# Placement of the second layer's vector range-reduction step relative to the interleaved attention work in the expert loop

A Trainium2 kernel in raw Bass, reviewed for correctness before it was run.

## The reference

~~~python
import numpy as np
import jax
import jax.numpy as jnp
def _softmax(x, axis=-1):
    return jax.nn.softmax(x, axis=axis)
def _gelu(x):
    return jax.nn.gelu(x, approximate=True)
def _silu(x):
    return jax.nn.silu(x)
def _sigmoid(x):
    return jax.nn.sigmoid(x)
def _layernorm(x, axis=-1, eps=1e-05):
    m = jnp.mean(x, axis=axis, keepdims=True)
    v = jnp.var(x, axis=axis, keepdims=True)
    return (x - m) / jnp.sqrt(v + eps)
def _scatter_add(tgt, idx, src, axis=0):
    return tgt.at[idx].add(src)
def _segment_sum(src, seg, n):
    return jax.ops.segment_sum(src, seg, n)
kernel_name = 'mk_recurrent_d2_jaxref_r8_4f5700'
def setup_inputs(seed: int=0):
    np.random.seed(seed)
    _w = jnp.asarray
    def _L0_attn_setup():
        import jax, jax.numpy as jnp
        import numpy as np
        H = 4
        DK = 128
        DV = 32
        LOW_RANK = 16
        GATE_NORM = 16.0
        CHUNK = 64
        EPS = 1e-05
        def _gla_chunk(q, k, v, gk):
            B, T, _, _ = q.shape
            NC, C = (T // CHUNK, CHUNK)
            scale = DK ** (-0.5)
            def chunks(a):
                return a.reshape(B, NC, C, H, a.shape[-1]).transpose(1, 0, 3, 2, 4)
            qc, kc, vc, gc = (chunks(q), chunks(k), chunks(v), chunks(gk))
            G = jnp.cumsum(gc, axis=-2)
            qg = qc * jnp.exp(G) * scale
            k_intra = kc * jnp.exp(-G)
            kg = kc * jnp.exp(G[..., -1:, :] - G)
            g_last = jnp.exp(G[..., -1, :])
            A = jnp.einsum('nbhik,nbhjk->nbhij', qg, k_intra)
            A = jnp.where(jnp.tril(jnp.ones((C, C), bool)), A, 0.0)
            o_intra = jnp.einsum('nbhij,nbhjv->nbhiv', A, vc)
            def step(S, inp):
                qg_, kg_, v_, gl_, oi_ = inp
                o = oi_ + jnp.einsum('bhck,bhkv->bhcv', qg_, S)
                S = S * gl_[..., :, None] + jnp.einsum('bhck,bhcv->bhkv', kg_, v_)
                return (S, o)
            S0 = jnp.zeros((B, H, DK, DV), q.dtype)
            _, o = jax.lax.scan(step, S0, (qg, kg, vc, g_last, o_intra))
            return o.transpose(1, 0, 3, 2, 4).reshape(B, T, H, DV)
        key = jax.random.key(seed)
        ks = jax.random.split(key, 10)
        Dm = 128
        Kd, Vd = (H * DK, H * DV)
        def lin(k, fan_in, fan_out):
            return jax.random.normal(k, (fan_in, fan_out), jnp.float32) * fan_in ** (-0.5)
        return {'x': jax.random.normal(ks[0], (4, 256, Dm), jnp.float32), 'Wq': lin(ks[1], Dm, Kd), 'Wk': lin(ks[2], Dm, Kd), 'Wv': lin(ks[3], Dm, Vd), 'Wg': lin(ks[4], Dm, Vd), 'Wgk1': lin(ks[5], Dm, LOW_RANK), 'Wgk2': lin(ks[6], LOW_RANK, Kd), 'bgk2': jnp.zeros((Kd,), jnp.float32), 'Wo': lin(ks[7], Vd, Dm), 'gnw': jnp.ones((DV,), jnp.float32)}
    _L0_attn_in = _L0_attn_setup()
    def _L0_ffn_setup():
        import jax, jax.numpy as jnp
        import numpy as np
        TOP_K = 2
        EPS = 1e-09
        key = jax.random.key(seed)
        ks = jax.random.split(key, 6)
        B, T, D, H, E = (4, 256, 128, 256, 8)
        x = jax.random.normal(ks[0], (B, T, D), dtype=jnp.float32)
        Wg = jax.random.normal(ks[1], (E, D), dtype=jnp.float32) * 0.02
        W1 = jax.random.normal(ks[2], (E, 2 * H, D), dtype=jnp.float32) * 0.02
        b1 = jax.random.normal(ks[3], (E, 2 * H), dtype=jnp.float32) * 0.02
        Wo = jax.random.normal(ks[4], (D, H), dtype=jnp.float32) * 0.02
        bo = jax.random.normal(ks[5], (D,), dtype=jnp.float32) * 0.02
        return {'x': x, 'Wg': Wg, 'W1': W1, 'b1': b1, 'Wo': Wo, 'bo': bo}
    _L0_ffn_in = _L0_ffn_setup()
    def _L1_attn_setup():
        import jax, jax.numpy as jnp
        import numpy as np
        N_HEAD = 16
        key = jax.random.key(seed)
        k1, k2, k3 = jax.random.split(key, 3)
        B, T, C = (4, 256, 128)
        x = jax.random.normal(k1, (B, T, C), dtype=jnp.float32)
        w_qkv = jax.random.normal(k2, (C, 3 * C), dtype=jnp.float32) * (1.0 / np.sqrt(C))
        w_proj = jax.random.normal(k3, (C, C), dtype=jnp.float32) * (1.0 / np.sqrt(C))
        return {'x': x, 'w_qkv': w_qkv, 'w_proj': w_proj}
    _L1_attn_in = _L1_attn_setup()
    def _L1_ffn_setup():
        import jax, jax.numpy as jnp
        import numpy as np
        TOPK = 2
        EPS = 1e-06
        key = jax.random.key(seed)
        ks = jax.random.split(key, 8)
        b, t, d, h, n = (2, 128, 128, 256, 16)
        x = jax.random.normal(ks[0], (b, t, d), dtype=jnp.float32)
        router_w = jax.random.normal(ks[1], (n, d), dtype=jnp.float32) * (1.0 / np.sqrt(d))
        router_bias = jnp.zeros((n,), dtype=jnp.float32)
        bank_mag = jax.random.normal(ks[2], (n, d, h), dtype=jnp.float32) * (1.0 / np.sqrt(d))
        bank_freq = jax.random.uniform(ks[3], (n, d, h), dtype=jnp.float32, minval=0.5, maxval=2.0) * (1.0 / np.sqrt(d))
        bank_phase = jax.random.uniform(ks[4], (n, h), dtype=jnp.float32, minval=-0.3, maxval=0.3)
        bank_down = jax.random.normal(ks[5], (n, h, d), dtype=jnp.float32) * (1.0 / np.sqrt(h))
        norm_w = jnp.ones((d,), dtype=jnp.float32)
        return {'x': x, 'router_w': router_w, 'router_bias': router_bias, 'bank_mag': bank_mag, 'bank_freq': bank_freq, 'bank_phase': bank_phase, 'bank_down': bank_down, 'norm_w': norm_w}
    _L1_ffn_in = _L1_ffn_setup()
    _d = {'L0_attn_x': _L0_attn_in['x'], 'L0_attn_Wq': _L0_attn_in['Wq'], 'L0_attn_Wk': _L0_attn_in['Wk'], 'L0_attn_Wv': _L0_attn_in['Wv'], 'L0_attn_Wg': _L0_attn_in['Wg'], 'L0_attn_Wgk1': _L0_attn_in['Wgk1'], 'L0_attn_Wgk2': _L0_attn_in['Wgk2'], 'L0_attn_bgk2': _L0_attn_in['bgk2'], 'L0_attn_Wo': _L0_attn_in['Wo'], 'L0_attn_gnw': _L0_attn_in['gnw'], 'L0_ffn_Wg': _L0_ffn_in['Wg'], 'L0_ffn_W1': _L0_ffn_in['W1'], 'L0_ffn_b1': _L0_ffn_in['b1'], 'L0_ffn_Wo': _L0_ffn_in['Wo'], 'L0_ffn_bo': _L0_ffn_in['bo'], 'L1_attn_w_qkv': _L1_attn_in['w_qkv'], 'L1_attn_w_proj': _L1_attn_in['w_proj'], 'L1_ffn_router_w': _L1_ffn_in['router_w'], 'L1_ffn_router_bias': _L1_ffn_in['router_bias'], 'L1_ffn_bank_mag': _L1_ffn_in['bank_mag'], 'L1_ffn_bank_freq': _L1_ffn_in['bank_freq'], 'L1_ffn_bank_phase': _L1_ffn_in['bank_phase'], 'L1_ffn_bank_down': _L1_ffn_in['bank_down'], 'L1_ffn_norm_w': _L1_ffn_in['norm_w']}
    _x0 = _d['L0_attn_x']
    _d['L0_attn_x'] = jax.random.normal(jax.random.fold_in(jax.random.key(seed), 1), (16, 256, 128), dtype=_x0.dtype)
    del _x0
    return _d
def reference(L0_attn_x, L0_attn_Wq, L0_attn_Wk, L0_attn_Wv, L0_attn_Wg, L0_attn_Wgk1, L0_attn_Wgk2, L0_attn_bgk2, L0_attn_Wo, L0_attn_gnw, L0_ffn_Wg, L0_ffn_W1, L0_ffn_b1, L0_ffn_Wo, L0_ffn_bo, L1_attn_w_qkv, L1_attn_w_proj, L1_ffn_router_w, L1_ffn_router_bias, L1_ffn_bank_mag, L1_ffn_bank_freq, L1_ffn_bank_phase, L1_ffn_bank_down, L1_ffn_norm_w):
    def _L0_attn_ref(x, Wq, Wk, Wv, Wg, Wgk1, Wgk2, bgk2, Wo, gnw):
        import jax, jax.numpy as jnp
        import numpy as np
        H = 4
        DK = 128
        DV = 32
        LOW_RANK = 16
        GATE_NORM = 16.0
        CHUNK = 64
        EPS = 1e-05
        def _gla_chunk(q, k, v, gk):
            B, T, _, _ = q.shape
            NC, C = (T // CHUNK, CHUNK)
            scale = DK ** (-0.5)
            def chunks(a):
                return a.reshape(B, NC, C, H, a.shape[-1]).transpose(1, 0, 3, 2, 4)
            qc, kc, vc, gc = (chunks(q), chunks(k), chunks(v), chunks(gk))
            G = jnp.cumsum(gc, axis=-2)
            qg = qc * jnp.exp(G) * scale
            k_intra = kc * jnp.exp(-G)
            kg = kc * jnp.exp(G[..., -1:, :] - G)
            g_last = jnp.exp(G[..., -1, :])
            A = jnp.einsum('nbhik,nbhjk->nbhij', qg, k_intra)
            A = jnp.where(jnp.tril(jnp.ones((C, C), bool)), A, 0.0)
            o_intra = jnp.einsum('nbhij,nbhjv->nbhiv', A, vc)
            def step(S, inp):
                qg_, kg_, v_, gl_, oi_ = inp
                o = oi_ + jnp.einsum('bhck,bhkv->bhcv', qg_, S)
                S = S * gl_[..., :, None] + jnp.einsum('bhck,bhcv->bhkv', kg_, v_)
                return (S, o)
            S0 = jnp.zeros((B, H, DK, DV), q.dtype)
            _, o = jax.lax.scan(step, S0, (qg, kg, vc, g_last, o_intra))
            return o.transpose(1, 0, 3, 2, 4).reshape(B, T, H, DV)
        B, T, Dm = x.shape
        q = (x @ Wq).reshape(B, T, H, DK)
        k = (x @ Wk).reshape(B, T, H, DK)
        v = (x @ Wv).reshape(B, T, H, DV)
        gk = jax.nn.log_sigmoid(x @ Wgk1 @ Wgk2 + bgk2) / GATE_NORM
        gk = gk.reshape(B, T, H, DK)
        o = _gla_chunk(q, k, v, gk)
        g = (x @ Wg).reshape(B, T, H, DV)
        o = o * jax.lax.rsqrt(jnp.mean(o * o, axis=-1, keepdims=True) + EPS) * gnw
        o = o * (g * jax.nn.sigmoid(g))
        return o.reshape(B, T, H * DV) @ Wo
    def _L0_ffn_ref(x, Wg, W1, b1, Wo, bo):
        import jax, jax.numpy as jnp
        import numpy as np
        TOP_K = 2
        EPS = 1e-09
        E = Wg.shape[0]
        gate_logits = jnp.einsum('btd,ed->bte', x, Wg)
        gate_scores = jax.nn.softmax(gate_logits, axis=-1)
        topk_val, topk_idx = jax.lax.top_k(gate_scores, TOP_K)
        topk_val = topk_val / (topk_val.sum(axis=-1, keepdims=True) + EPS)
        comb = (jax.nn.one_hot(topk_idx, E, dtype=x.dtype) * topk_val[..., None]).sum(axis=-2)
        out = jnp.zeros_like(x)
        for e in range(E):
            h = jnp.einsum('btd,hd->bth', x, W1[e]) + b1[e]
            a, b = jnp.split(h, 2, axis=-1)
            g = a * jax.nn.sigmoid(b)
            eo = jnp.einsum('bth,dh->btd', g, Wo) + bo
            out = out + eo * comb[..., e:e + 1]
        return out
    def _L1_attn_ref(x, w_qkv, w_proj):
        import jax, jax.numpy as jnp
        import numpy as np
        N_HEAD = 16
        B, T, C = x.shape
        H = N_HEAD
        D = C // H
        qkv = x @ w_qkv
        q, k, v = jnp.split(qkv, 3, axis=-1)
        q = q.reshape(B, T, H, D).transpose(0, 2, 1, 3)
        k = k.reshape(B, T, H, D).transpose(0, 2, 1, 3)
        v = v.reshape(B, T, H, D).transpose(0, 2, 1, 3)
        scale = 1.0 / np.sqrt(D).astype(np.float32)
        att = jnp.einsum('bhqd,bhkd->bhqk', q, k) * scale
        causal = jnp.tril(jnp.ones((T, T), dtype=bool))
        att = jnp.where(causal[None, None], att, jnp.finfo(att.dtype).min)
        att = jax.nn.softmax(att, axis=-1)
        y = jnp.einsum('bhqk,bhkd->bhqd', att, v)
        y = y.transpose(0, 2, 1, 3).reshape(B, T, C)
        return y @ w_proj
    def _L1_ffn_ref(x, router_w, router_bias, bank_mag, bank_freq, bank_phase, bank_down, norm_w):
        import jax, jax.numpy as jnp
        import numpy as np
        TOPK = 2
        EPS = 1e-06
        b, t, d = x.shape
        scores = jnp.einsum('btd,nd->btn', x, router_w) + router_bias
        topv, topi = jax.lax.top_k(scores, TOPK)
        weights = jax.nn.softmax(topv, axis=-1)
        fx = x.reshape(b * t, d)
        mag = jnp.einsum('td,ndh->tnh', fx, bank_mag)
        freq = jnp.einsum('td,ndh->tnh', fx, bank_freq)
        hidden = jnp.tanh(mag) * jnp.cos(jax.nn.softplus(freq) + 0.1 + bank_phase[None, :, :])
        out_all = jnp.einsum('tnh,nhd->tnd', hidden, bank_down)
        ti = topi.reshape(b * t, TOPK)
        sel = jnp.take_along_axis(out_all, ti[:, :, None], axis=1)
        out = jnp.einsum('tkd,tk->td', sel, weights.reshape(b * t, TOPK)).reshape(b, t, d)
        out = out * jax.lax.rsqrt(jnp.mean(out * out, axis=-1, keepdims=True) + EPS) * norm_w
        return out
    x = L0_attn_x
    xn = _layernorm(x, axis=-1)
    s = _L0_attn_ref(xn, L0_attn_Wq, L0_attn_Wk, L0_attn_Wv, L0_attn_Wg, L0_attn_Wgk1, L0_attn_Wgk2, L0_attn_bgk2, L0_attn_Wo, L0_attn_gnw)
    g = _silu(_L0_ffn_ref(xn, L0_ffn_Wg, L0_ffn_W1, L0_ffn_b1, L0_ffn_Wo, L0_ffn_bo))
    x = x + s * g
    xn = _layernorm(x, axis=-1)
    s = _L1_attn_ref(xn, L1_attn_w_qkv, L1_attn_w_proj)
    g = _silu(_L1_ffn_ref(xn, L1_ffn_router_w, L1_ffn_router_bias, L1_ffn_bank_mag, L1_ffn_bank_freq, L1_ffn_bank_phase, L1_ffn_bank_down, L1_ffn_norm_w))
    x = x + s * g
    return x
_drawn_inputs = setup_inputs
def setup_inputs(seed=0):
    import zlib
    import numpy as np
    out = dict(_drawn_inputs(seed))
    spreads = {'L0_attn_bgk2': (0.0, 0.1),
     'L0_attn_gnw': (1.0, 0.2),
     'L1_ffn_router_bias': (0.0, 0.1),
     'L1_ffn_norm_w': (1.0, 0.2)}
    factors = {}
    for name, (base, spread) in spreads.items():
        noise = np.random.default_rng([zlib.crc32(name.encode()), seed]).standard_normal(out[name].shape)
        drawn = base * np.exp(spread * noise) if base else spread * noise
        out[name] = jnp.asarray(drawn.astype(out[name].dtype))
    for name, factor in factors.items():
        out[name] = (out[name] * factor).astype(out[name].dtype)
    return out
~~~

## The kernel before

This version passed the check below.

Parts that the change does not touch are left out, as marked.

~~~python
import concourse.bass as bass
from concourse import mybir
from contextlib import ExitStack
from functools import partial
F32 = mybir.dt.float32
BF16 = mybir.dt.bfloat16
I32 = mybir.dt.int32
ACT = mybir.ActivationFunctionType
ALU = mybir.AluOpType
AX = mybir.AxisListType.X
NT, NB, NG = 32, 16, 8
EXPERTS = (8, 16)
GROUPS = (18, 20)
TWO_PI = 6.2831845
INV2PI = 0.15915494309189535
MAGIC = 12582912.0
EXP_LN, EXP_TANH, TANH_SIN = "natural_log_exp_and_others", "exp_and_others", "silu_and_others"
OUTPUTS_EARLY = 7
S1_ROUNDS = ((0, (0, 1, 2, 3)), (1, (0, 1)), (1, (2, 3)))
S2_ROUNDS = ((0, (0, 1)), (0, (2, 3)), (1, (0, 1, 2, 3)))
class Sig:
    def __init__(self, sem, per):
        self.sem, self.per = sem, per
    def at(self, unit, step=None):
        return self.sem, unit * self.per + (self.per if step is None else step + 1)
class Ring:
    def __init__(self, banks):
        self.banks, self.n, self.until = banks, 0, [()] * len(banks)
    def take(self, *until):
        i = self.n % len(self.banks)
        self.n += 1
        before, self.until[i] = self.until[i], until
        return self.banks[i], before
def bc(ap, axis, shape):
    return ap.unsqueeze(axis).to_broadcast(shape)
def build(nc, A, out):
    with ExitStack() as ctx:
        words = 53208
        arena = ctx.enter_context(nc.sbuf_tensor("arena", [128, words], F32))
        psum = [ctx.enter_context(nc.psum_tensor(f"bank{i}", [128, 512], F32)) for i in range(8)]
        xs = [nc.dram_tensor(f"xs{l}", (G * 512, 129), F32).ap() for l, G in enumerate(GROUPS)]
        ys = [nc.dram_tensor(f"ys{l}", (8192 + 1024, 128), F32).ap() for l in range(2)]
        def sig(name, per=1):
            return Sig(ctx.enter_context(nc.semaphore(name)), per)
        pos = [0]
        def sb(n, dt=F32):
# ... lines 47 to 50 left out
            v = arena[:, o:o + w]
            return v if dt == F32 else v.bitcast(dt)
        x = sb(4096).rearrange("p (t d) -> p t d", t=NT)
        xnf = sb(129 * NT)
# ... lines 55 to 104 left out
        MF = sb(16384, BF16).rearrange("p (z c) -> p z c", z=2)
        rsc1 = pos[0]
        DN = sb(4096)
# ... lines 108 to 126 left out
        QT, KT = ([sb(1024, BF16).rearrange("p (g q) -> p g q", g=4) for _ in range(2)] for _ in range(2))
# ... lines 128 to 130 left out
        PT = [sb(4096).rearrange("p (i g q) -> p i g q", i=4, g=4), sb(2048).rearrange("p (i g q) -> p i g q", i=4, g=4)]
        OT = [sb(512) for _ in range(2)]
# ... lines 133 to 144 left out
        def scratch(l):
            E = EXPERTS[l]
# ... lines 147 to 151 left out
            if l == 0:
                r["onesc"] = osq_all
            return r
        RS = (scratch(0), scratch(1))
        sqb = ((nscr, RS[0]["inc"]), (RS[1]["inc"][:, 0:512], RS[1]["inc"][:, 512:1024]))
# ... lines 157 to 213 left out
        def last_scatter(l, i):
            return rows_moved[i].sem, 64 * l + 64
        def outputs_stored(l, n):
            return 64 * ((0, 9)[l] + n)
        def fetched(l, g):
            return ld_x[g].sem, 16 + 32 * (l + 1)
        SQUARE, VARIANCE, SCALE, TURN, MOVE, LOGITS, CHOOSE = range(7)
        lags = ((1, 2, 3, 3, 4, 4, 5), (0, 1, 2, 2, 2, 3, 3))
        def due(l, stage, g):
            h = g - lags[l][stage]
            return h if 0 <= h < NG else None
        def walk(do):
            def mha(a, b):
                for i in range(a, b):
                    if i % 5 < 3:
                        do["mha1"](i // 5, i % 5)
                    else:
                        do["mha2"](i // 5, i % 5 - 3)
            do["setup"]()
            for g in range(NG + 5):
# ... lines 234 to 260 left out
            do["mha_begin"]()
            for g in range(NG + 5):
                do["join"](0, g)
                if g >= 2:
                    do["norm"](1, g - 2)
                if g >= 5:
                    mha(5 * (g - 5) // 2, 5 * (g - 4) // 2)
                if g >= 2:
                    do["norm_end"](g - 2)
            do["route"](1)
            for t in range(7):
                for e in range(18 * t // 7, 18 * (t + 1) // 7):
                    do["scatter"](1, e, 18)
                    mha(20 + e, 21 + e)
                do["mf"](t)
            do["mf"](7)
            do["ffn1_begin"]()
            done, left = 38, 41
            for g in range(21):
                do["ffn1"](g, 0)
                do["ffn1"](g, 1)
                n = -(-left // (19 - g)) if g < 19 else g - 19
                mha(done, done + (n + 1) // 2)
                do["ffn1"](g, 2)
                mha(done + (n + 1) // 2, done + n)
                done, left = done + n, left - n
            mha(done, 90)
            for g in range(NG + 5):
                do["last_join"](g)
            do["end"]()
        block = ctx.enter_context(nc.Block())
        @block.tensor
        def _(eng):
            rings = [Ring(psum[0:4])]
            o_banks, gate_banks = psum[4:6], psum[6:8]
            def bank(key, *until):
                b, before = rings[0].take(*until)
                for w in before:
                    eng.wait_ge(*w)
                bank_of[key] = b
                return b
            mm = partial(eng.matmul, start=True, stop=True, skip_group_check=True)
            def expert_logits(l, g):
                h, E = due(l, LOGITS, g), EXPERTS[l]
                if h is not None:
                    u = 8 * l + h
                    b = bank(("logits", u), l_moved.at(u))
                    eng.wait_ge(*n_moved.at(u))
                    if h == 0:
                        eng.wait_ge(*ld[f"rw{l}"].at(0))
                    for k in range(4):
# ... lines 312 to 337 left out
            def route(l):
                N, O = 64 * EXPERTS[l], one_hot[:, 0:64 * EXPERTS[l]]
# ... lines 340 to 358 left out
            def gate_out(b):
                G = g1T[b % 2]
# ... lines 361 to 445 left out
            def gla(t, part):
                def at(b):
                    return 0 <= b < NB
                if part == 0:
                    if at(t - 4):
# ... lines 451 to 474 left out
            which = {}
            def turn(l, g):
                xsb = (xsb0, xsb1)[l][g % 2]
                k = bank(("turn", l, g), x_lo[l].at(g))
                eng.wait_ge(ld_rows[g % 2].sem, 16 * ((0, 9)[l] + g // 2 + 1))
                for j in range(4):
# ... lines 481 to 491 left out
            def expert_up(l, g, j):
# ... lines 493 to 509 left out
                for c in range(4):
                    hi, lo = (Wv[:, z, 128 * c:128 * c + 128] for z in range(2))
                    k = bank_of[(("a", "b"), ("mag", "freq"))[l][c // 2], g, j // 2]
                    o = k[:, 256 * (j % 2) + 128 * (c % 2):256 * (j % 2) + 128 * (c % 2) + 128]
                    mm(o, hi, b[:, 0, c4], stop=False)
                    mm(o, hi, b[:, 1, c4], start=False, stop=False)
                    i = mm(o, lo, b[:, 0, c4], start=False, stop=(l == 1))
                    if l == 0:
                        i = mm(o, b1r[:, 128 * c:128 * c + 128], b1s[:, bass.DynSlice(v * 128, 128)], start=False)
# ... lines 519 to 529 left out
            def down1(g):
# ... lines 531 to 534 left out
                for j in range(4):
                    v = which[1, g, j]
                    D = DN[:, bass.DynSlice(v * 256, 256)]
# ... lines 538 to 542 left out
            def ffn0(g, part):
                if part < 2 and g < 18:
                    expert_up(0, g, 2 * part)
                    expert_up(0, g, 2 * part + 1)
                    if part == 1 and g + 1 < 18:
                        turn(0, g + 1)
                        experts_of(0, g + 1)
                if g >= 1 and part == (1 if g == 17 else 2):
                    down0(g - 1)
            def ffn1(g, part):
                if part < 2 and g < 20:
                    expert_up(1, g, 2 * part)
                    expert_up(1, g, 2 * part + 1)
                    if part == 1 and g + 1 < 20:
                        turn(1, g + 1)
                        experts_of(1, g + 1)
                if part == 2 and g >= 1:
# ... lines 560 to 579 left out
            def s1_four(b, n):
                u, gs = S1_ROUNDS[n]
                Q, K = QT[b % 2], KT[b % 2]
# ... lines 583 to 599 left out
            def s2_four(b, n):
                kt_, gs = S2_ROUNDS[n]
                Q, K = QT[b % 2], KT[b % 2]
# ... lines 603 to 617 left out
            def weigh(b, z):
                V = Ve[b % 2]
# ... lines 620 to 652 left out
            def mha1(t, n):
# ... lines 654 to 662 left out
                if n == 1 and 0 <= t - 2 < NB:
                    project1(t - 2)
            def mha2(t, part):
                if part == 0:
                    if t < NB:
                        values1(t)
                    if t + 1 < NB:
                        queries_keys1(t + 1, 0)
                    if t < NB:
                        maxima_turned(t)
                    if 0 <= t - 1 < NB:
                        weigh(t - 1, 0)
                        weigh(t - 1, 1)
                    return
                if t + 1 < NB:
                    queries_keys1(t + 1, 1)
                if 0 <= t - 1 < NB:
                    outputs_turned(t - 1)
            def all_banks():
                r = Ring(psum)
                for i in range(4):
                    r.until[i] = rings[0].until[(rings[0].n + i) % 4]
                r.banks = [rings[0].banks[(rings[0].n + i) % 4] for i in range(4)] + psum[4:8]
                for i in range(2):
                    r.until[4 + i], r.until[6 + i] = (o_y.at(NB - 1, i),), (decay.at(NB - 1, i),)
                rings[0] = r
            def nothing(*_):
                pass
            walk({"setup": nothing, "set_gates": nothing, "set_later": nothing, "norm": norm, "norm_end": norm_end, "gla": gla, "route": route, "scatter": nothing, "w1": nothing,
                  "ffn0_begin": lambda: turn(0, 0), "ffn0": ffn0, "mha_begin": all_banks, "join": nothing, "last_join": nothing, "mha1": mha1, "mha2": mha2,
                  "mf": nothing, "ffn1_begin": lambda: turn(1, 0), "ffn1": ffn1, "end": nothing})
        @block.scalar
        def _(eng):
            loaded = [None]
            def table(name):
                if loaded[0] != name:
                    eng.preload_act_table_set(name)
                    loaded[0] = name
            act = eng.activation
            def norm(l, g):
                h = due(l, SCALE, g)
                if h is not None:
                    u = 8 * l + h
                    k, xo = st[u % (8, 4)[l]], xn[:, 4 * h:4 * h + 4, :]
                    eng.wait_ge(*powed.at(u))
                    for j in range(4):
                        act(xo[:, j], xo[:, j], ACT.Identity, scale=k[:, 8 + j:9 + j]).then_inc(normed.sem, 1)
                h = due(l, SQUARE, g)
                if h is not None:
                    u = 8 * l + h
                    eng.wait_ge(*centred.at(u))
                    if u == 8:
                        eng.wait_ge(*s0_done.at(NB - 1))
                    if h >= 2:
                        eng.wait_ge(*varied.at(u - 2, 0))
                    act(sqb[l][h % 2].rearrange("p (t d) -> p t d", t=4), xn[:, 4 * h:4 * h + 4, :], ACT.Square).then_inc(squared.sem, 1)
# ... lines 719 to 749 left out
            def w1(c):
                b = yb0[c % 2]
                eng.wait_ge(ld_w1[c % 2].sem, 16 * (c // 2 + 1))
                act(W1[:, 0, 512 * c:512 * c + 512], b, ACT.Copy).then_inc(w1_hi.sem, 1)
            def mf(c):
                b = rbuf[c % 2]
                eng.wait_ge(ld_mf[c % 2].sem, 16 * (c // 2 + 1))
# ... lines 757 to 820 left out
            def gla(t, part):
                def at(b):
                    return 0 <= b < NB
                if part == 0:
                    if at(t - 4):
# ... lines 826 to 837 left out
                else:
# ... lines 839 to 842 left out
                    if at(t - 4):
                        attended(t - 4)
            def hi(l, g):
                eng.wait_ge(*turned[l].at(g))
                if g >= 2:
                    eng.wait_ge(*up[l].at(g - 2))
                elif g == 0:
                    eng.wait_ge(*routed[l].at(0))
                act(xTb[g % 2][:, 0, :], bank_of["turn", l, g][:, :], ACT.Copy).then_inc(x_hi[l].sem, 1)
            def gates0(g, p):
                table(EXP_TANH)
# ... lines 854 to 859 left out
            def ffn0(g, part):
                if part < 2 and g < 18:
                    gates0(g, part)
                    if part == 1 and g + 1 < 18:
                        hi(0, g + 1)
            def hidden1(g, p):
                T, U = tb[g % 2], ub[g % 2]
# ... lines 867 to 880 left out
            def softplus1(g):
                U = ub[g % 2]
# ... lines 883 to 887 left out
            def sine1(g):
                U = ub[g % 2]
                table(TANH_SIN)
                eng.wait_ge(*f1_wrap.at(g))
                act(U, U, ACT.Sin, scale=-TWO_PI).then_inc(f1_sin.sem, 1)
            def ffn1(g, part):
                if part < 2 and g < 20:
                    hidden1(g, part)
                if part == 0 and g >= 1:
                    sine1(g - 1)
                if part == 1 and g < 20:
                    if g + 1 < 20:
                        hi(1, g + 1)
                    softplus1(g)
                if part == 2 and g >= 1:
# ... lines 903 to 908 left out
            def join(l, g):
                if g < NG:
                    Y = cbuf[g].rearrange("p (k t d) -> p k t d", k=2, t=4)
# ... lines 912 to 988 left out
            def mha1(t, n):
                if t == 0 and n == 0:
                    heads_hi(0, 0)
                    heads_hi(0, 1)
                if 0 <= t - 1 < NB:
                    exps(t - 1, n)
                if n == 0 and 0 <= t - 2 < NB:
                    heads_moved(t - 2)
                if n == 1 and 0 <= t - 2 < NB:
                    projected(t - 2)
            def mha2(t, part):
                if part == 0:
                    if t < NB:
                        values_moved1(t)
                    if t + 1 < NB:
                        heads_hi(t + 1, 0)
                    if t < NB:
                        maxima_moved(t)
                    if 0 <= t - 1 < NB:
                        weighed_moved(t - 1)
                    return
                if t + 1 < NB:
                    heads_hi(t + 1, 1)
            def nothing(*_):
                pass
            walk({"setup": nothing, "set_gates": nothing, "set_later": nothing, "norm": norm, "norm_end": norm_end, "gla": gla, "route": route, "scatter": nothing, "w1": w1,
                  "ffn0_begin": lambda: hi(0, 0), "ffn0": ffn0, "mha_begin": nothing, "join": join, "last_join": last_join, "mha1": mha1, "mha2": mha2,
                  "mf": mf, "ffn1_begin": lambda: hi(1, 0), "ffn1": ffn1, "end": nothing})
        @block.vector
        def _(eng):
            tt, ts, stt, cp = eng.tensor_tensor, eng.tensor_scalar, eng.scalar_tensor_tensor, eng.tensor_copy
            red = partial(eng.tensor_reduce, axis=AX)
            def setup():
                eng.wait_ge(*ld["cst"].at(0))
                ts(idt, thr, part, None, ALU.add).then_inc(id_table.sem, 1)
            def set_gates():
                eng.wait_ge(*ld["gk2"].at(0))
                cp(Wgk2b[0:82, :], Wgk2[0:82, :]).then_inc(set_dve.sem, 1)
                tt(trib, tri, ones, ALU.subtract).then_inc(set_dve.sem, 1)
                cp(onesb, ones).then_inc(set_dve.sem, 1)
                eng.wait_ge(*set_dve.at(0, 0))
                tt(Wgk2b[64:81, :], Wgk2[64:81, :], Wgk2b[64:81, :], ALU.subtract).then_inc(set_dve.sem, 1)
            def set_later():
                for o, i in ((identb, ident), (negb, negm_c), (negtb, negm_r)):
                    cp(o, i).then_inc(set_dve.sem, 1)
                for g in range(4):
                    ts(selb[:, g, :], ones, picks[:, g:g + 1], None, ALU.mult).then_inc(set_dve.sem, 1)
                eng.wait_ge(*ld["wo"].at(0))
                eng.wait_ge(*ld["gnw"].at(0))
                ts(Wo, Wo, gnw, None, ALU.mult).then_inc(set_dve.sem, 1)
                eng.wait_ge(*ld["b1"].at(0))
                cp(b1r, b1f).then_inc(set_dve.sem, 1)
                for n, c in enumerate(b_part):
# ... lines 1042 to 1075 left out
            def logits_taken(l, g):
                h, E = due(l, CHOOSE, g), EXPERTS[l]
                if h is not None:
                    u, n = 8 * l + h, 4 * E
                    L = RS[l]["cu"][:, n * h:n * h + n]
# ... lines 1081 to 1093 left out
            def choose(l, h):
                E, C, Z = EXPERTS[l], chosen[l], 16 * EXPERTS[l]
# ... lines 1096 to 1127 left out
            def route(l):
                E, R, C = EXPERTS[l], RS[l], routed[l]
                N, sh2 = 64 * E, [128, E, 64]
                O = one_hot[:, 0:N]
# ... lines 1132 to 1185 left out
            def w1(c):
                eng.wait_ge(*w1_hi.at(c))
                tt(W1[:, 1, 512 * c:512 * c + 512], yb0[c % 2], W1[:, 0, 512 * c:512 * c + 512], ALU.subtract).then_inc(w1_lo.sem, 1)
            def mf(c):
                eng.wait_ge(*mf_hi.at(c))
                cs = slice(1024 * c, 1024 * c + 1024)
# ... lines 1192 to 1255 left out
            def gla(t, part):
                def at(b):
                    return 0 <= b < NB
                if part == 0:
                    if at(t - 1):
# ... lines 1261 to 1274 left out
                elif at(t - 1):
                    scaled(t - 1)
            def lo(l, g):
                eng.wait_ge(*x_hi[l].at(g))
                tt(xTb[g % 2][:, 1, :], bank_of["turn", l, g][:, :], xTb[g % 2][:, 0, :], ALU.subtract).then_inc(x_lo[l].sem, 1)
            def hidden0(g, p):
                eng.wait_ge(*f0_tanh.at(g, p))
                if p == 0 and g >= 2:
                    eng.wait_ge(*down[0].at(g - 2))
                elif p == 0:
                    eng.wait_ge(zeroed[0].sem, 16 * 9)
                    eng.wait_ge(zeroed[1].sem, 16 * 10)
                stt(hb[g % 2][:, 512 * p:512 * p + 512], thb[p], 1.0, bank_of["a", g, p][:, :], ALU.add, ALU.mult).then_inc(f0_h.sem, 1)
            def biased0(g):
                y, sh = yb0[g % 2], [128, 4, 128]
                eng.wait_ge(*down[0].at(g))
                if g >= 2:
                    eng.wait_ge(stored_y[g % 2].sem, outputs_stored(0, g // 2))
                else:
                    eng.wait_ge(*w1_lo.at(7))
                    eng.wait_ge(*ld["bo"].at(0))
                tt(y.rearrange("p (j d) -> p j d", j=4), bank_of["down", 0, g][:, :].rearrange("p (j d) -> p j d", j=4), bc(bo_b, 1, sh),
                   ALU.add).then_inc(y_out[0].sem, 1)
            def ffn0(g, part):
                if part < 2 and g < 18:
                    hidden0(g, part)
                    if part == 1 and g + 1 < 18:
                        lo(0, g + 1)
                if part == 2 and g >= 1:
                    biased0(g - 1)
            def wrap1(g):
                U, R = ub[g % 2], rbuf[g % 2]
                eng.wait_ge(*f1_soft.at(g))
                eng.wait_ge(*f1_phase.at(g))
                stt(R, U, INV2PI, R, ALU.mult, ALU.add).then_inc(f1_wrap.sem, 1)
                eng.wait_ge(*f1_wrap.at(g, 0))
                ts(U, R, MAGIC, None, ALU.add).then_inc(f1_wrap.sem, 1)
                eng.wait_ge(*f1_wrap.at(g, 1))
                stt(U, U, MAGIC, R, ALU.subtract, ALU.subtract).then_inc(f1_wrap.sem, 1)
            def relu1(g, p):
                R, cs = rbuf[g % 2], slice(512 * p, 512 * p + 512)
                eng.wait_ge(*f1_act.at(g, 2 * p + 1))
                if p == 0 and g < 2:
                    eng.wait_ge(*mf_lo.at(7))
                elif p == 0:
                    eng.wait_ge(*f1_wrap.at(g - 2))
                ts(R[:, cs], bank_of["freq", g, p][:, :], 0.0, INV2PI, ALU.max, ALU.mult).then_inc(f1_relu.sem, 1)
            def last_product():
                T, U = tb[1], ub[1]
                eng.wait_ge(*f1_h.at(18))
                eng.wait_ge(*f1_sin.at(19))
                tt(T, T, U, ALU.mult).then_inc(f1_h.sem, 1)
            def ffn1(g, part):
                if part == 0 and g == 20:
                    last_product()
                if part < 2 and g < 20:
                    relu1(g, part)
                if part == 1 and g + 1 < 20:
                    lo(1, g + 1)
                if part == 2 and g < 20:
                    wrap1(g)
            def join(l, g):
                if g < NG:
                    Y, q_ = cbuf[g].rearrange("p (k t d) -> p k t d", k=2, t=4), wts[0][1][:, 4 * g:4 * g + 4]
                    eng.wait_ge(*fetched(0, g))
                    for j in range(4):
                        stt(Y[:, 0, j], Y[:, 1, j], q_[:, j:j + 1], Y[:, 0, j], ALU.mult, ALU.add).then_inc(j_summed.sem, 1)
            def last_join(g):
                h = g - 4
                if 0 <= h < NG:
                    ya = cbuf[h][:, 512:1024]
                    s = s_all[:, 4 * h:4 * h + 4, :].rearrange("p t d -> p (t d)")
                    eng.wait_ge(*j_tanh.at(8 + h))
                    eng.wait_ge(*s1_done.at(2 * h + 1))
                    stt(ya, ya, 2.0, s, ALU.mult, ALU.mult).then_inc(j_gated.sem, 1)
                    xg = x[:, 4 * h:4 * h + 4, :].rearrange("p t d -> p (t d)")
                    eng.wait_ge(*j_gated.at(h))
                    tt(xg, xg, ya, ALU.add).then_inc(last_joined.sem, 1)
                h = g - 2
                if 0 <= h < NG:
                    ms = st[4 + h % 4][:, 0:4]
                    eng.wait_ge(*j_sq.at(h))
                    stt(ms, ms, 1.0 / 128, wts[1][0][:, 4 * h:4 * h + 4], ALU.mult, ALU.add).then_inc(j_dve.sem, 1)
                if g < NG:
                    Y, q_ = cbuf[g].rearrange("p (k t d) -> p k t d", k=2, t=4), wts[1][1][:, 4 * g:4 * g + 4]
                    eng.wait_ge(*fetched(1, g))
# ... lines 1361 to 1378 left out
            def heads_split(b, half):
                for n in (2 * half, 2 * half + 1):
                    T = (QT, KT)[n // 2][b % 2][:, 2 * (n % 2):2 * (n % 2) + 2, :].rearrange("p g q -> p (g q)")
# ... lines 1382 to 1410 left out
                        eng.wait_ge(*m_y.at(b - 1))
                    eng.reciprocal(r, k[:, :, 8:9].rearrange("p h o -> p (h o)")).then_inc(m_y.sem, 1)
                    eng.wait_ge(*m_y.at(b, 2 * u))
                    tt(yt[:, 128 * u:128 * u + 128].rearrange("p (h c) -> p h c", h=16), k[:, :, 0:8], bc(r, 2, [128, 16, 8]), ALU.mult).then_inc(m_y.sem, 1)
            def mha1(t, n):
                if t == 0 and n == 0:
                    heads_split(0, 0)
                    heads_split(0, 1)
                if t < NB:
                    maxima(t, n)
            def mha2(t, part):
                if part == 0:
                    if t + 1 < NB:
                        heads_split(t + 1, 0)
                    if 0 <= t - 1 < NB:
                        weighed_moved(t - 1)
                    return
                if t + 1 < NB:
                    heads_split(t + 1, 1)
                if 0 <= t - 1 < NB:
                    heads(t - 1)
            def nothing(*_):
                pass
            walk({"setup": setup, "set_gates": set_gates, "set_later": set_later, "norm": norm, "norm_end": norm_end, "gla": gla, "route": route, "scatter": nothing, "w1": w1,
                  "ffn0_begin": lambda: lo(0, 0), "ffn0": ffn0, "mha_begin": mha_begin, "join": join, "last_join": last_join, "mha1": mha1, "mha2": mha2,
                  "mf": mf, "ffn1_begin": lambda: lo(1, 0), "ffn1": ffn1, "end": nothing})
        @block.gpsimd
        def _(eng):
            tt = eng.tensor_tensor
            def setup():
                eng.memset(half, -0.5).then_inc(set_pool.sem, 1)
                eng.memset(zero, 0.0).then_inc(set_pool.sem, 1)
                eng.wait_ge(*ld["cst"].at(0))
                eng.wait_ge(*set_pool.at(0, 1))
                eng.tensor_copy(zero_id, pads).then_inc(padded.sem, 1)
                for b in range(2):
                    eng.memset(g1T[b][0:96, :], 1.0).then_inc(set_pool.sem, 1)
                eng.memset(smask, 1.0).then_inc(set_pool.sem, 1)
                eng.wait_ge(*set_pool.at(0, 4))
                eng.memset(smask.rearrange("p (c i) -> p c i", i=64)[:, :, 0:1], 0.0).then_inc(set_pool.sem, 1)
                for b in bufV:
                    eng.memset(b, 0.0).then_inc(set_pool.sem, 1)
            def set_later():
                eng.wait_ge(*ld["wo0"].at(0))
                eng.tensor_scalar(Wo0, Wo0, 0.5, None, ALU.mult).then_inc(set_pool.sem, 1)
                eng.wait_ge(*ld["proj"].at(0))
                eng.tensor_scalar(Wproj, Wproj, 0.5, None, ALU.mult).then_inc(set_pool.sem, 2)
            def begin0():
                set_later()
                ids(0, 0)
            def power(o, n):
                return tt(o, o, half[:, 0:n], ALU.pow)
            def norm(l, g):
                h = due(l, VARIANCE, g)
# ... lines 1465 to 1474 left out
            def part_multiplied(k):
                t = 1 + k // 3
                return gate2.at(t) if k % 3 == 0 else vv.at(t - 1) if k % 3 == 1 else qk.at(t - 1)
            def fifth_multiplied(i):
                t, r = i // 5, i % 5
                return m_s2.at(t - 1, 4 * r + 3) if r < 3 else m_pv.at(t - 1) if r == 3 else m_ot.at(t - 1)
            def scatter(l, i, n):
                if i >= 2:
# ... lines 1483 to 1493 left out
                for m in range(64 * i // n, 64 * (i + 1) // n):
# ... lines 1495 to 1502 left out
                    eng.indirect_dma_start(xs[l][:, :], bass.IndirectOffsetOnAxis(ap=slot_i[l][:, m:m + 1], axis=0),
                                           xrow[:, t, :], None).then_inc(rows_moved[m % 16].sem, 16)
            def ids(l, g):
                if g >= 4:
                    eng.wait_ge(stored_y[g % 2].sem, outputs_stored(l, g // 2 - 1))
# ... lines 1508 to 1517 left out
            def experts0(g, part):
                if part == 0 and g + 1 < GROUPS[0]:
                    ids(0, g + 1)
                if part == 2 and g >= 1:
                    store(0, g - 1)
# ... lines 1523 to 1538 left out
            def ffn1(g):
                if g < 20:
                    R = rbuf[g % 2]
# ... lines 1542 to 1546 left out
            def product1(g):
                T, U = tb[g % 2], ub[g % 2]
                eng.wait_ge(*f1_sin.at(g))
                tt(T, T, U, ALU.mult).then_inc(f1_h.sem, 1)
            def experts1(g, part):
                if part == 0 and 1 <= g < 20:
                    product1(g - 1)
                if part == 0 and g + 1 < GROUPS[1]:
                    ids(1, g + 1)
                if part == 1:
                    ffn1(g)
                if part == 2 and g >= 1:
                    store(1, g - 1)
            def join(l, g):
                h = g - 1
                if 0 <= h < NG:
                    ya = cbuf[h][:, 512:1024]
                    xg, s = (a[:, 4 * h:4 * h + 4, :].rearrange("p t d -> p (t d)") for a in (x, s_all))
                    eng.wait_ge(*j_tanh.at(h))
                    eng.wait_ge(*s0_done.at(2 * h + 1))
                    tt(ya, ya, s, ALU.mult).then_inc(joined.sem, 1)
                    eng.wait_ge(*joined.at(h, 0))
                    tt(xg, xg, ya, ALU.add).then_inc(joined.sem, 1)
            def last_join(g):
                h = g - 2
                if 0 <= h < NG:
                    ms = st[4 + h % 4][:, 0:4]
                    eng.wait_ge(*j_dve.at(h))
                    power(ms, 4).then_inc(j_pow.sem, 1)
            def nothing(*_):
                pass
            walk({"setup": setup, "set_gates": nothing, "set_later": nothing, "norm": norm, "norm_end": nothing, "gla": gla, "route": route, "scatter": scatter, "w1": nothing,
                  "ffn0_begin": begin0, "ffn0": experts0, "mha_begin": nothing, "join": join, "last_join": last_join, "mha1": nothing, "mha2": nothing,
                  "mf": nothing, "ffn1_begin": lambda: ids(1, 0), "ffn1": experts1, "end": nothing})
        @block.sync
        def _(eng):
            dma = eng.dma_start
            xd = A["x"].rearrange("(t p) d -> p t d", p=128)
            od = out.rearrange("(t p) d -> p t d", p=128)
            def setup():
                dma(x[:, 0:4, :], xd[:, 0:4, :]).then_inc(ld_x[0].sem, 16)
                dma(cst, A["cst"]).then_inc(ld["cst"].sem, 16)
                for g in range(1, NG):
                    dma(x[:, 4 * g:4 * g + 4, :], xd[:, 4 * g:4 * g + 4, :]).then_inc(ld_x[g].sem, 16)
                for name, o, a in (("rw0", rw[0], "rw0"), ("gk1", Wgk1, "Wgk1"), ("gk2", Wgk2[0:82, :], "Wgk2"), ("wq", Wq, "Wq"),
                                   ("wk", Wk, "Wk"), ("wvg", Wvg, "Wvg"), ("wo", Wo, "Wo"), ("gnw", gnw, "gnw"), ("b1", b1f, "b1"), ("sel", b1s, "sel"),
                                   ("wo0", Wo0, "Wo0"), ("bo", bo_b, "bo")):
                    dma(o, A[a]).then_inc(ld[name].sem, 16)
                eng.wait_ge(*padded.at(0))
                for l, G in enumerate(GROUPS):
                    for o in range(0, G * 512, 1024):
                        dma(xs[l][o:o + 1024, :].rearrange("(p r) d -> p (r d)", p=128), zero).then_inc(zeroed[l].sem, 16)
                for name, o, a in (("v", Wv, "Wv"), ("proj", Wproj, "Wproj"), ("rw1", rw[1], "rw1"), ("rb", rb, "rb"), ("nw", nw, "nw")):
                    dma(o, A[a]).then_inc(ld[name].sem, 16)
                for c in range(8):
                    if c >= 2:
                        eng.wait_ge(*w1_lo.at(c - 2))
                    dma(yb0[c % 2], A["W1"][:, 512 * c:512 * c + 512]).then_inc(ld_w1[c % 2].sem, 16)
            def rows(l, g):
# ... lines 1606 to 1610 left out
                dma(b.rearrange("p (j d) -> p j d", j=4), src).then_inc(ld_rows[g % 2].sem, 16)
            def begin(l):
                for i in range(16):
                    eng.wait_ge(*last_scatter(l, i))
# ... lines 1615 to 1620 left out
            def experts0(g, part):
                if part == 2:
                    ffn(0, g)
            def experts1(g, part):
                if part == 2:
                    ffn(1, g)
# ... lines 1627 to 1630 left out
            def route(l):
                if l == 1:
                                        dma(phe[0:16, :], A["phase"]).then_inc(ld["phase"].sem, 16)
            def mf(c):
                if c >= 2:
                    eng.wait_ge(*mf_lo.at(c - 2))
# ... lines 1637 to 1641 left out
            def fetch(l, g):
                Y = cbuf[g].rearrange("p (k t d) -> p k t d", k=2, t=4)
                for k in range(2):
                    src = ys[l][4096 * k + 512 * g:4096 * k + 512 * g + 512, :].rearrange("(t p) d -> p t d", p=128)
                    dma(Y[:, k], src).then_inc(ld_x[g].sem, 16)
            def join(l, g):
                if g == 0:
                    eng.wait_ge(*pn.at(NB - 1))
                    for h in range(NG):
                        fetch(l, h)
                    dma(Wqk, A["Wqk"]).then_inc(ld["qk"].sem, 16)
            def last_join(g):
                if g == 0:
                    for i in range(2):
                        eng.wait_ge(stored_y[i].sem, outputs_stored(1, 10))
                    for h in range(NG):
                        fetch(1, h)
                h = g - 5
                if 0 <= h < NG:
                    eng.wait_ge(*last_joined.at(h))
                    dma(od[:, 4 * h:4 * h + 4, :], x[:, 4 * h:4 * h + 4, :]).then_inc(stored.sem, 16)
            def end():
                eng.wait_ge(stored.sem, 16 * NG)
            def nothing(*_):
                pass
            walk({"setup": setup, "set_gates": nothing, "set_later": nothing, "norm": nothing, "norm_end": nothing, "gla": nothing, "route": route, "scatter": nothing, "w1": nothing,
                  "ffn0_begin": lambda: begin(0), "ffn0": experts0, "mha_begin": mha_begin, "join": join, "last_join": last_join, "mha1": nothing,
                  "mha2": nothing, "mf": mf, "ffn1_begin": lambda: begin(1), "ffn1": experts1, "end": end})
def _layout(v):
    import numpy as np
    a = {}
    c = np.ascontiguousarray
    a["x"] = c(v["L0_attn_x"].reshape(4096, 128))
    a["Wq"], a["Wk"] = c(v["L0_attn_Wq"]), c(v["L0_attn_Wk"])
    a["Wvg"] = c(np.concatenate([v["L0_attn_Wv"], v["L0_attn_Wg"]], axis=1))
    w1, w2, b2 = v["L0_attn_Wgk1"], v["L0_attn_Wgk2"], v["L0_attn_bgk2"][None, :]
    z1, z2 = np.zeros((128, 16), np.float32), np.zeros((16, 512), np.float32)
    a["Wgk1"] = c(np.concatenate([w1, z1, w1, z1, w1], axis=1))
    a["Wgk2"] = c(np.concatenate([w2, z2, w2, z2, w2, b2, b2], axis=0))
    a["Wo"] = c(v["L0_attn_Wo"])
    a["gnw"] = c(np.tile(v["L0_attn_gnw"], 4)[:, None])
    a["rw0"] = c(v["L0_ffn_Wg"].T)
    a["W1"] = c(v["L0_ffn_W1"].transpose(2, 0, 1).reshape(128, 4096))
    pad = np.zeros((104, 1), np.float32)
    a["b1"] = c(np.concatenate([np.tile(v["L0_ffn_b1"], (3, 1)), np.tile(pad, (1, 512))]))
    a["sel"] = c(np.concatenate([np.tile(np.repeat(np.eye(8), 128, axis=1), (3, 1)), np.tile(pad, (1, 1024))]).astype(mybir.dt.np(BF16)))
    a["Wo0"] = c(v["L0_ffn_Wo"].T.reshape(2, 128, 128).transpose(1, 0, 2))
    a["bo"] = c(np.broadcast_to(v["L0_ffn_bo"], (128, 128)))
    a["Wv"], a["Wproj"] = c(v["L1_attn_w_qkv"][:, 256:]), c(v["L1_attn_w_proj"])
    a["Wqk"] = c(np.tile(v["L1_attn_w_qkv"][:, :256].reshape(128, 32, 1, 8), (1, 1, 4, 1)).reshape(128, 1024))
    a["rw1"] = c(v["L1_ffn_router_w"].T)
    a["rb"] = c(np.broadcast_to(v["L1_ffn_router_bias"], (128, 16)))
    mf = np.concatenate([v["L1_ffn_bank_mag"].transpose(1, 0, 2), v["L1_ffn_bank_freq"].transpose(1, 0, 2)], axis=2)
    a["MF"] = c(mf.reshape(128, 16 * 512))
    a["phase"] = c(v["L1_ffn_bank_phase"])
    a["DN"] = c(v["L1_ffn_bank_down"].reshape(16, 2, 128, 128).transpose(2, 0, 1, 3).reshape(128, 4096))
# ... lines 1698 to 1708 left out
    a["cst"] = c(np.concatenate([z.astype(np.float32) for z in cst], axis=1))
    return a
def kernel(**inputs):
    import numpy as np
# ... lines 1713 to 1717 left out
    for name, a in _layout({k: np.asarray(z) for k, z in inputs.items()}).items():
        arrays[f"in_{name}"] = a
        aps[name] = nc.dram_tensor(f"in_{name}", a.shape, mb.dt.from_np(a.dtype), kind="ExternalInput").ap()
    out = nc.dram_tensor("out_x", (4096, 128), mb.dt.float32, kind="ExternalOutput").ap()
    build(nc, aps, out)
    r = run(nc, [arrays], core_ids=[0])
    return r.results[0]["out_x"].reshape(16, 256, 128)
~~~

## The change

In the second layer's expert loop, VectorE reduces the cosine argument with three instructions per group, `wrap1(g)`. These wait on ScalarE's softplus and on GpSimd's phase add. The change gives the step its own slot in `walk`, after the second slice of attention steps, so VectorE can do ready attention work while those two inputs are produced. The sine that consumes the result is issued only in the next iteration, so the later slot should not delay it.

~~~diff
--- before.py
+++ after.py
@@ -282,8 +282,9 @@
                 n = -(-left // (19 - g)) if g < 19 else g - 19
                 mha(done, done + (n + 1) // 2)
                 do["ffn1"](g, 2)
                 mha(done + (n + 1) // 2, done + n)
+                do["wrap"](g)
                 done, left = done + n, left - n
             mha(done, 90)
             for g in range(NG + 5):
                 do["last_join"](g)
@@ -689,9 +690,9 @@
             def nothing(*_):
                 pass
             walk({"setup": nothing, "set_gates": nothing, "set_later": nothing, "norm": norm, "norm_end": norm_end, "gla": gla, "route": route, "scatter": nothing, "w1": nothing,
                   "ffn0_begin": lambda: turn(0, 0), "ffn0": ffn0, "mha_begin": all_banks, "join": nothing, "last_join": nothing, "mha1": mha1, "mha2": mha2,
-                  "mf": nothing, "ffn1_begin": lambda: turn(1, 0), "ffn1": ffn1, "end": nothing})
+                  "mf": nothing, "ffn1_begin": lambda: turn(1, 0), "wrap": nothing, "ffn1": ffn1, "end": nothing})
         @block.scalar
         def _(eng):
             loaded = [None]
             def table(name):
@@ -1012,9 +1013,9 @@
             def nothing(*_):
                 pass
             walk({"setup": nothing, "set_gates": nothing, "set_later": nothing, "norm": norm, "norm_end": norm_end, "gla": gla, "route": route, "scatter": nothing, "w1": w1,
                   "ffn0_begin": lambda: hi(0, 0), "ffn0": ffn0, "mha_begin": nothing, "join": join, "last_join": last_join, "mha1": mha1, "mha2": mha2,
-                  "mf": mf, "ffn1_begin": lambda: hi(1, 0), "ffn1": ffn1, "end": nothing})
+                  "mf": mf, "ffn1_begin": lambda: hi(1, 0), "wrap": nothing, "ffn1": ffn1, "end": nothing})
         @block.vector
         def _(eng):
             tt, ts, stt, cp = eng.tensor_tensor, eng.tensor_scalar, eng.scalar_tensor_tensor, eng.tensor_copy
             red = partial(eng.tensor_reduce, axis=AX)
@@ -1302,8 +1303,10 @@
                         lo(0, g + 1)
                 if part == 2 and g >= 1:
                     biased0(g - 1)
             def wrap1(g):
+                if g == 20:
+                    return
                 U, R = ub[g % 2], rbuf[g % 2]
                 eng.wait_ge(*f1_soft.at(g))
                 eng.wait_ge(*f1_phase.at(g))
                 stt(R, U, INV2PI, R, ALU.mult, ALU.add).then_inc(f1_wrap.sem, 1)
@@ -1330,10 +1333,8 @@
                 if part < 2 and g < 20:
                     relu1(g, part)
                 if part == 1 and g + 1 < 20:
                     lo(1, g + 1)
-                if part == 2 and g < 20:
-                    wrap1(g)
             def join(l, g):
                 if g < NG:
                     Y, q_ = cbuf[g].rearrange("p (k t d) -> p k t d", k=2, t=4), wts[0][1][:, 4 * g:4 * g + 4]
                     eng.wait_ge(*fetched(0, g))
@@ -1432,9 +1433,9 @@
             def nothing(*_):
                 pass
             walk({"setup": setup, "set_gates": set_gates, "set_later": set_later, "norm": norm, "norm_end": norm_end, "gla": gla, "route": route, "scatter": nothing, "w1": w1,
                   "ffn0_begin": lambda: lo(0, 0), "ffn0": ffn0, "mha_begin": mha_begin, "join": join, "last_join": last_join, "mha1": mha1, "mha2": mha2,
-                  "mf": mf, "ffn1_begin": lambda: lo(1, 0), "ffn1": ffn1, "end": nothing})
+                  "mf": mf, "ffn1_begin": lambda: lo(1, 0), "wrap": wrap1, "ffn1": ffn1, "end": nothing})
         @block.gpsimd
         def _(eng):
             tt = eng.tensor_tensor
             def setup():
@@ -1576,9 +1577,9 @@
             def nothing(*_):
                 pass
             walk({"setup": setup, "set_gates": nothing, "set_later": nothing, "norm": norm, "norm_end": nothing, "gla": gla, "route": route, "scatter": scatter, "w1": nothing,
                   "ffn0_begin": begin0, "ffn0": experts0, "mha_begin": nothing, "join": join, "last_join": last_join, "mha1": nothing, "mha2": nothing,
-                  "mf": nothing, "ffn1_begin": lambda: ids(1, 0), "ffn1": experts1, "end": nothing})
+                  "mf": nothing, "ffn1_begin": lambda: ids(1, 0), "wrap": nothing, "ffn1": experts1, "end": nothing})
         @block.sync
         def _(eng):
             dma = eng.dma_start
             xd = A["x"].rearrange("(t p) d -> p t d", p=128)
@@ -1665,9 +1666,9 @@
             def nothing(*_):
                 pass
             walk({"setup": setup, "set_gates": nothing, "set_later": nothing, "norm": nothing, "norm_end": nothing, "gla": nothing, "route": route, "scatter": nothing, "w1": nothing,
                   "ffn0_begin": lambda: begin(0), "ffn0": experts0, "mha_begin": mha_begin, "join": join, "last_join": last_join, "mha1": nothing,
-                  "mha2": nothing, "mf": mf, "ffn1_begin": lambda: begin(1), "ffn1": experts1, "end": end})
+                  "mha2": nothing, "mf": mf, "ffn1_begin": lambda: begin(1), "wrap": nothing, "ffn1": experts1, "end": end})
 def _layout(v):
     import numpy as np
     a = {}
     c = np.ascontiguousarray
~~~

## The check

The check is the build for the chip, then a run in the instruction-level simulator with its race detector on. The run must end, and the outputs must be finite and agree with the reference within bounds. The ways it can end:

A. it passes
B. a data race: two accesses to the same memory (SBUF, PSUM or DRAM) that nothing orders, a PSUM bank conflict among them
C. a semaphore race: a wait that different increments can meet, or an increment or clear that is not ordered with a wait and can change what the wait sees
D. deadlock or hang: instructions wait on each other for ever, whether the build finds the cycle, the simulator stops, or the run times out
E. NaN or inf turns up in an output or on the way
F. wrong values: finite, but they differ from the reference by more than the check allows
G. a read of memory that was never written or still holds another tile's data, or an access out of bounds
H. the build refuses the kernel: no space, an operand or instruction that the hardware rules do not allow, or a check of the builder such as low-precision accumulation
I. the chip stops the program with an error

## The review, before the run

**What moves.** `wrap1(g)` ran in `ffn1(g, 2)` on VectorE. It now runs at `do["wrap"](g)`, after `mha(done + (n + 1) // 2, done + n)`. With `done, left = 38, 41`, n is 3, 3, 3, then 2 for g = 3..18, 0 at g = 19 and 1 at g = 20. The second slice therefore holds exactly one step for g = 0..18 (40, 43, 46, 48, 50, … 78) and none at 19 or 20. VectorE's order changes by one attention step per group. No other engine's order changes.

**Deadlock, the main risk.** A cycle needs that attention step, or work ahead of it on another engine, to wait for `f1_wrap.at(g)`.
- The visible waits on `f1_wrap` are `sine1`, `relu1` (`f1_wrap.at(g - 2)`) and the two inside `wrap1`.
- ScalarE calls `sine1(g - 1)` in part 0 of iteration g, after the new slot of `wrap(g - 1)`.
- TensorE's `ffn1(g, 2)` precedes the crossed step and runs `down1(g - 1)`. Its chain is `f1_h` of g-1, `product1(g - 1)`, `f1_sin.at(g - 1)`, `f1_wrap.at(g - 1)`. VectorE finished that at the end of iteration g-1.
- ScalarE's and GpSimd's part 2 in iteration g also serve group g-1 (`g >= 1`, `store(1, g - 1)`).
- The inputs of `wrap1(g)` are `f1_soft.at(g)` from `softplus1(g)` in part 1 and `f1_phase.at(g)` from GpSimd's `ffn1(g)` in part 1. Both precede the slot and neither needs the wrap of the same group.

Walk order thus remains a valid sequential schedule.

**Tail.** `wrap1(20)` returns at once. `wrap(19)` runs at the end of iteration 19. In iteration 20, `sine1(19)` waits for it, and `last_product` waits for `f1_sin.at(19)`. `mha(done, 90)` then starts at 80, as before.

**Counts.** `f1_wrap` gets three increments per group from VectorE only: values 3g+1, 3g+2 and 3g+3, 60 in all. Calls occur once for each g in 0..19, in order, so every threshold keeps its meaning. `f1_h` is untouched: GpSimd makes 19 products, and VectorE makes the last after `f1_h.at(18)`.

**`rbuf[g % 2]`.** In the expert loop the writers are `relu1`, GpSimd's phase add and the first wrap instruction. `relu1(g, 0)` for g >= 2 waits for `f1_wrap.at(g - 2)`. After the move, `wrap1(g)` is followed by `relu1(g + 1, 0)`, which uses the other buffer and waits for `f1_wrap.at(g - 1)`.

**`ub[g % 2]`.** ScalarE writes it and `f1_soft` guards the wrap's read. The wrap rewrites it, `sine1` waits for the full count, and `product1` waits for `f1_sin`. The next writer of that buffer is `hidden1(g + 2)`, whose waits are unchanged and come at least one iteration later.

**Same-engine hazards.** The Trainium skill's VectorE page warns that program order alone does not make a read-after-write safe there. The three instructions keep `f1_wrap.at(g, 0)` and `f1_wrap.at(g, 1)` between them.

**Later reuse.** The second layer's `cbuf` fetch waits for `outputs_stored(1, 10)` on both buffers. That follows `down1(19)`, hence `f1_h`, `f1_sin` and `f1_wrap` of group 19. No buffer is released on the old position of the wrap.

**PSUM.** `wrap1` touches no bank. The `freq` bank is read in `relu1`, which has not moved.

**Dispatch.** All five `walk` dictionaries gain `"wrap"`: `nothing` on four engines and `wrap1` on VectorE. The old call in `ffn1` is removed, so nothing runs twice.

**Numerics.** Operands, constants and order within a group are the same.

**Least trusted place.** The omitted bodies of `hidden1`, GpSimd's `ffn1` and the attention steps deserve the least trust. An attention buffer shared with `ub` or `rbuf` could have been ordered by VectorE's old sequence. Both sets are live through the same loop and several engines write them, so such sharing would already have failed.

A 94%, B 2%, C 0.5%, D 2%, E 0.3%, F 0.5%, G 0.3%, H 0.3%, I 0.1%.

Forecast: A.

## The result

The version passed the check. It also gave the right result on a Trainium2 chip.

## An earlier try

An earlier version of this change failed with a data race:

~~~text
PsumBankConflict: PSUM bank conflict (core 0): Activation READ(bank5) and the earlier DVE READ(bank5) both use PSUM bank 5, partitions 0-31, and nothing orders them: the earlier instruction is DVE instruction #752 and engine Activation is only synchronized with DVE instructions through #751. Two engines may not access one 2048-byte PSUM bank within the same 32-partition quadrant at the same time, reads included and whether or not their bytes overlap (here partitions 0-127 on DVE and 0-127 on Activation): the bank is one single-ported RAM per partition and the hardware does not arbitrate. On trn2 the NEFF runs to completion and NRT reports TRAINIUM_NC_ERROR_TYPE_PSUM_COLLISION (NRT_EXEC_COMPLETED_WITH_ERR, code 1004), a colliding read can return corrupted data and a colliding Activation or DVE write is mostly dropped; measured for every pairing of a PE write, an Activation read or write and a DVE read or write in one block, clean across quadrants and across banks. Order the two with a semaphore wait, or put them on different banks. (neuron-cc's scheduler fences such pairs, in a pass concourse does not run; Tile serializes the accesses to each PSUM bank.)
[cut]
~~~

From that version to this one:

~~~diff
--- before.py
+++ after.py
@@ -1310,19 +1310,19 @@
                 eng.wait_ge(*f1_soft.at(g))
                 eng.wait_ge(*f1_phase.at(g))
                 stt(R, U, INV2PI, R, ALU.mult, ALU.add).then_inc(f1_wrap.sem, 1)
                 eng.wait_ge(*f1_wrap.at(g, 0))
                 ts(U, R, MAGIC, None, ALU.add).then_inc(f1_wrap.sem, 1)
                 eng.wait_ge(*f1_wrap.at(g, 1))
                 stt(U, U, MAGIC, R, ALU.subtract, ALU.subtract).then_inc(f1_wrap.sem, 1)
             def relu1(g, p):
                 R, cs = rbuf[g % 2], slice(512 * p, 512 * p + 512)
-                eng.wait_ge(*up[1].at(g, 2 * p + 1))
+                eng.wait_ge(*f1_act.at(g, 2 * p + 1))
                 if p == 0 and g < 2:
                     eng.wait_ge(*mf_lo.at(7))
                 elif p == 0:
                     eng.wait_ge(*f1_wrap.at(g - 2))
                 ts(R[:, cs], bank_of["freq", g, p][:, :], 0.0, INV2PI, ALU.max, ALU.mult).then_inc(f1_relu.sem, 1)
             def last_product():
                 T, U = tb[1], ub[1]
                 eng.wait_ge(*f1_h.at(18))
                 eng.wait_ge(*f1_sin.at(19))
~~~

## Which parts matter

Each of these was run through the same check:

- the change without its part at lines 286 to 286 (from `done, left = done + n, left - n`) of the kernel before: deadlocked ("DeadlockException: Deadlock detected! / simulate(): machine quiescent with 22 timeline(s) still parked — deadlock: /   core 0 I-19297: parked on SemWait { wait: SyncWait { sync_type: semaphore, id: 222, ant_name: Some("f1_wrap"), wait_mode: sem_ge_imm, wait_value: Some(3), wait_reg: None }, receive_overhead_ns: 8 }")

## Why

The change adds a `wrap` slot on VectorE and removes the old call. It holds for these reasons.

**Someone still produces `f1_wrap`, and early enough.** The slot `do["wrap"](g)` stands at the end of iteration g, after the second attention slice. ScalarE's consumer `sine1(g - 1)` stands in part 0 of the next iteration, so `wrap1(0)` comes before `sine1(0)` in walk order.

The run with a part left out shows that this call alone feeds the semaphore. Without it the machine stops with an instruction parked on `f1_wrap`, wait value `Some(3)`. With three increments per group, that is `f1_wrap.at(0)`.

The holder, `wrap1(0)`, belongs at the end of iteration 0 and was never issued. The first waiter in code order is `sine1(0)` in iteration 1. VectorE also waits for that value, in `relu1(2, 0)` in iteration 2. To get there it must first pass `lo(1, 2)`, which waits for `x_hi`. ScalarE issues the matching `hi(1, 2)` only after `sine1(0)`. By the printed code the parked instruction is therefore ScalarE's, although the message names no engine.

**The later position closes no cycle.** For g = 0..18, `wrap1(g)` now follows exactly one more attention step. TensorE's work in part 2 of iteration g is taken to be `down1(g - 1)`: the guard `if part == 2 and g >= 1:` is printed, the call under it is not. That leads back to group g-1, whose wrap VectorE finished in the iteration before. The inputs `f1_soft.at(g)` and `f1_phase.at(g)` come from part 1 of iteration g. The completed run agrees.

**The last trip is guarded.** The loop runs g = 0..20, but `softplus1` runs only for `g < 20`. The lines `if g == 20:` and `return` replace the old `g < 20` test. Without them `wrap1(20)` would wait for an `f1_soft` count that never comes, and VectorE would not reach `mha(done, 90)` (not run). If the old call had stayed in `ffn1`, there would be six increments per group and the thresholds would lose their meaning (not run).

**The `freq` PSUM bank has two readers kept apart.** The earlier try decides this. It differs from the passing version in one line: `relu1` waited on `up[1].at(g, 2 * p + 1)`. By its name and use, `up` reports the TensorE up-projection, so that wait orders the bank's writer before VectorE's read. It does not order ScalarE's read against VectorE's. The tool reported an Activation read and an earlier DVE read of bank 5, with "nothing orders them".

Restoring `eng.wait_ge(*f1_act.at(g, 2 * p + 1))` removed the report. VectorE then starts its read only after the ScalarE step that raises `f1_act`. Two reads are enough for a conflict: the Trainium skill's page "PSUM — Partial Sum Buffer" states that two engines on one bank and quadrant at the same time collide, reads against reads included.

**Within a group** the three instructions keep their order through `f1_wrap.at(g, 0)` and `f1_wrap.at(g, 1)`. `rbuf` reuse keeps `f1_wrap.at(g - 2)` in `relu1`, two trips back.

**Not settled.** The bodies of `hidden1`, `softplus1`, GpSimd's `ffn1` and the attention steps are left out in whole or in part, so that ScalarE reads the `freq` bank, and which instructions raise `f1_act`, `f1_soft` and `f1_phase`, is inferred from names and use. The conflict message names a bank, not a tensor. No run shows whether the move saves time.

## On a chip

The version also gave the right result on a Trainium2 chip, so correctness is not left to the simulator alone; whether the later slot makes the kernel faster is shown nowhere. The two waits inside `wrap1` matter there: the Trainium skill's page "VectorE: DVE Perf Modes" reports stale reads between consecutive VectorE instructions with no semaphore between them.

## The review in hindsight

The forecast was right. The deciding step was the deadlock trace: it listed the visible waits on `f1_wrap`, took TensorE's part 2 to serve group g-1 (the call itself is not printed), and concluded that walk order is a valid sequential schedule. The count of one crossed attention step for g = 0..18 and the check of trip 20 also hold. The run without the new call confirms that a wait needs the three increments of `wrap1(0)`; by the printed code it is the one in `sine1(0)`.

The PSUM step was right, since `relu1` and its wait did not change, but it left one thing unsaid. The review closed PSUM with "`wrap1` touches no bank. The `freq` bank is read in `relu1`, which has not moved." That covers where the instruction stands, but not what orders ScalarE's read of the same bank against VectorE's. The line that does so is `eng.wait_ge(*f1_act.at(g, 2 * p + 1))`, unchanged from the passing kernel. It was printed, and quoting it would have closed the point; the earlier try failed when that wait was swapped. Here the omission cost nothing.

## What to carry to other kernels

When a step moves to a new slot in a hand-synchronised kernel, place its producers and every consumer in code order, and check the first and last trip, where a dropped call or guard leaves a wait that nothing meets. Before replacing a wait by one that fires earlier, list everything the old wait ordered. A wait on the writer of a PSUM bank does not separate two engines that both read it, and two reads of one bank and quadrant by different engines, with nothing ordering them, are already a conflict.
